# A change to a kernel

A Trainium2 kernel in raw Bass. Each change is traced through the code before it is run; then its result is given, and at the end why.

## The inputs

From the reference program:

~~~python
kernel_name = 'mk_macaron_d1_jaxref_r8_ab15b7'
~~~

The reference program's inputs, by name, type and shape:

~~~text
L0_attn_x: float32 [32, 256, 128]
L0_attn_Wqkv: float32 [384, 128]
L0_attn_bqkv: float32 [384]
L0_attn_Wout: float32 [128, 128]
L0_attn_bout: float32 [128]
L0_attn_proj: float32 [16, 8, 64]
L0_ffn_W1: float32 [128, 512]
L0_ffn_b1: float32 [512]
L0_ffn_W2: float32 [512, 128]
L0_ffn_b2: float32 [128]
L0_ffn_ln_gamma: float32 [128]
L0_ffn_ln_beta: float32 [128]
L0_ffn_Wr: float32 [128, 8]
L0_ffn_br: float32 [8]
~~~

## The kernel

This version passes the check below. Parts that the changes do not touch are left out, as marked.

~~~python
import math
from contextlib import ExitStack
import concourse.bass as bass
from concourse import mybir
F32 = mybir.dt.float32
F16 = mybir.dt.float16
F32R = mybir.dt.float32r
I32 = mybir.dt.int32
ALU = mybir.AluOpType
ACT = mybir.ActivationFunctionType
AX_X = mybir.AxisListType.X
P = 128
# ... lines 13 to 16 left out
class Steps:
    def __init__(self, eng, sem, before):
        self.eng, self.sem, self.before, self.n = eng, sem, before, 0
    def __call__(self, ins):
        self.n += 1
        ins.then_inc(self.sem, 1)
        self.eng.wait_ge(self.sem, self.before + self.n)
def macaron_kernel(nc, x_in, Wqkv, bqkv, Wout, bout, proj, W1, b1, W2, b2, gamma, beta, Wr, br, out):
    B, S, C = x_in.shape
    H, D, M = proj.shape
    FF = W1.shape[1]
    E = Wr.shape[1]
    G = B * S // P
    SUB = 4
    T = SUB * P
    NT = G // SUB
    NSEQ = T // S
    FC = FF // P
# ... lines 35 to 37 left out
    HG = 4
    GROUPS = H // HG
# ... lines 40 to 42 left out
    COPIES = P // (HG * D)
    VW = 32
# ... lines 45 to 48 left out
    with ExitStack() as ctx:
        def sb(name, shape, dt=F32):
            return ctx.enter_context(nc.sbuf_tensor(name, shape, dt))
        def bank(name):
            return ctx.enter_context(nc.psum_tensor(name, [P, 512], F32))
        def sem(name):
            return ctx.enter_context(nc.semaphore(name))
        x = sb("x_all", [P, G, C])
        ident = sb("ident", [P, P])
        causal = sb("causal", [P, AW])
        w1 = [sb("w1_clean", [P, FC, P]), sb("w1_perturbed", [P, FC, P])]
        w2 = [sb("w2_clean", [P, FC, P]), sb("w2_perturbed", [P, FC, P])]
        b1c = [sb("b1_clean", [P, FC]), sb("b1_perturbed", [P, FC])]
        b2c = [sb("b2_clean", [P, 1]), sb("b2_perturbed", [P, 1])]
# ... lines 63 to 78 left out
        w1h = [sb("w1h_clean", [P, FC, P], F32R), sb("w1h_perturbed", [P, FC, P], F32R)]
        w1l = [sb("w1l_clean", [P, FC, P], F32R), sb("w1l_perturbed", [P, FC, P], F32R)]
        wr_g = sb("wr_g", [P, VW])
        beta_wide = sb("beta_wide", [P, P])
        wr_l = sb("wr_l", [P, E])
        logit_b = sb("logit_b", [P, E])
        BITS = 31
        mag = [sb("abs_w1", [P, FF]), sb("abs_w2", [P, FF])]
        ab1 = sb("abs_b1", [P, FC])
        ab2 = sb("abs_b2", [P, 1])
        ab1_row = sb("abs_b1_row", [P, FF])
        ab2_row = sb("abs_b2_row", [P, C])
# ... lines 91 to 97 stand in the diff
        keep = [sb(f"keep{g}", [P, 2], I32) for g in range(2)]
        cnt = [sb(f"cnt{g}", [P, 2], F16) for g in range(2)]
        bits = sb("bits", [P, BITS], I32)
        bits_f = sb("bits_f", [P, BITS])
        n_less = sb("n_less", [P, FC + 1])
        n_more = sb("n_more", [P, FC + 1])
        bn6 = sb("bn6", [P, SUB, 6])
        mv = sb("mean_var", [P, SUB, 2])
        minus_half = sb("minus_half", [P, SUB])
# ... lines 107 to 110 left out
        rstd = sb("rstd", [P, SUB])
        ratio = sb("ratio", [P, SUB])
        rstd2 = sb("rstd2", [P, SUB])
        xn = sb("xn", [P, SUB, C])
# ... lines 115 to 120 stand in the diff
        zmax = sb("zmax", [P, SUB])
        ez = sb("ez", [P, SUB, E])
        esum = sb("esum", [P, SUB])
        etot = sb("etot", [P, SUB])
        erec = sb("erec", [P, SUB])
# ... lines 126 to 136 stand in the diff
        rden = sb("rden", [P, SUB, HG])
        ctxn = sb("ctxn", [P, SUB, C])
        ctxnT = sb("ctxnT", [P, T])
# ... lines 140 to 146 stand in the diff
        L_BANK = bk[6]
        Q_BANK, KEY_BANK = bk[0], bk[1]
        S_BANK = [bk[2], bk[3], bk[4]]
        C_BANK = bk[5]
# ... lines 151 to 156 left out
        x_loaded = sem("x_loaded")
# ... lines 158 to 163 left out
        search_step = sem("search_step")
        mask_ready = sem("mask_ready")
        cnt_psum = sem("cnt_psum")
        cnt_ready = sem("cnt_ready")
        tot_ready = sem("tot_ready")
        b_loaded = sem("b_loaded")
# ... lines 170 to 173 left out
        weights_ready = sem("weights_ready")
# ... lines 175 to 179 left out
        xnT_psum = sem("xnT_psum")
        xnT_ready = sem("xnT_ready")
        xnTh_step = sem("xnTh_step")
        xnT_split = sem("xnT_split")
# ... lines 184 to 188 left out
        b_ready = sem("b_ready")
        ratio_step = sem("ratio_step")
        rstd2_ready = sem("rstd2_ready")
        logT_psum = sem("logT_psum")
        logT_ready = sem("logT_ready")
# ... lines 194 to 199 stand in the diff
        hid_ready = sem("hid_ready")
        hid_used = sem("hid_used")
        y_ready = sem("y_ready")
        ytok_psum = sem("ytok_psum")
        y_added = sem("y_added")
# ... lines 205 to 225 left out
        N_W, N_COLS, N_B, N_X = 3, 7 + COPIES * HG, FC + 3, 5
# ... lines 227 to 229 left out
        def _(sp):
# ... lines 231 to 255 left out
            with sp.Fori(0, NT) as i:
                sp.wait_ge(y_added, 2 * (i + NT) + 3)
                sp.dma_start(out_dram[:, bass.ds(i * SUB, SUB), :], x[:, bass.ds(i * SUB, SUB), :]).then_inc(stored, 16)
            sp.wait_ge(stored, 16 * NT)
        @block.scalar
        def _(act):
            column = lambda v: v.rearrange("(f a) -> f a", a=1)
            row = lambda v, n: v.rearrange("(a c) -> a c", a=1).to_broadcast([P, n])
            for c in range(FC):
                act.dma_start(b1c[0][:, c:c + 1], column(b1[c * P:(c + 1) * P])).then_inc(b_loaded, 16)
            act.dma_start(b2c[0][:, :], column(b2)).then_inc(b_loaded, 16)
            act.dma_start(ab1_row[:, :], row(b1, FF)).then_inc(b_loaded, 16)
            act.dma_start(ab2_row[:, :], row(b2, C)).then_inc(b_loaded, 16)
            for a in range(2):
                act.dma_start(bqk_sb[:, a:a + 1], column(bqkv[a * C:(a + 1) * C])).then_inc(cols_loaded, 16)
            act.dma_start(gamma_sb[:, :], column(gamma)).then_inc(cols_loaded, 16)
            act.dma_start(beta_sb[:, :], column(beta)).then_inc(cols_loaded, 16)
            act.dma_start(bv_rows[:, :], row(bqkv[2 * C:3 * C], C)).then_inc(cols_loaded, 16)
            act.dma_start(bout_rows[:, :], row(bout, C)).then_inc(cols_loaded, 16)
            act.dma_start(br_rows[:, :], row(br, E)).then_inc(cols_loaded, 16)
            def xnT_copy(n):
                act.wait_ge(xnT_psum, n + 1)
                nc.scalar.copy(xnT[:, :], X_BANK[:, :]).then_inc(xnT_ready, 1)
# ... lines 279 to 286 stand in the diff
                    if k >= 4:
                        act.wait_ge(hid_used, K2 * t + k - 3)
                    nc.scalar.activation(hid[k % 4][:, :], H_BANK[k % 3][:, :], ACT.Gelu_apprx_tanh,
                                         bias=b1c[e][:, c:c + 1]).then_inc(hid_ready, 1)
                    if k == 1:
                        act.wait_ge(logT_psum, t + 1)
                        nc.scalar.copy(logT[:, :], L_BANK[:, 0:P]).then_inc(logT_ready, 1)
                    if k == 5:
                        act.wait_ge(hid_used, K2 * t + FC)
                        nc.scalar.activation(yT[0][:, :], Y_BANK[0][:, :], ACT.Identity,
                                             bias=b2c[0][:, 0:1]).then_inc(y_ready, 1)
# ... lines 298 to 303 stand in the diff
                    if p >= 2 and a == 0:
                        act.wait_ge(score_psum, COMBOS * i + 4 * (p - 1))
                    nc.scalar.activation(dst[p % 2][:, :], src[:, :], ACT.Relu).then_inc(feat_ready, 1)
            def qk_high(i, a):
# ... lines 308 to 311 left out
                nc.scalar.activation(qk_part[0][:, a, :], X_BANK[:, :], ACT.Identity,
                                     bias=bqk_sb[:, a:a + 1]).then_inc(qk_high_ready, 1)
            def ctx_copy(i, g):
                act.wait_ge(aw_used, BATCHES * i + NSEQ * (g + 1))
                nc.scalar.copy(ctxT[g % 2][:, :], C_BANK[:, :]).then_inc(ctxT_ready, 1)
            def ctxn_copy(i):
                act.wait_ge(ctxnT_psum, i + 1)
                nc.scalar.copy(ctxnT[:, :], T_BANK[:, :]).then_inc(ctxnT_ready, 1)
            def attn_body(i, n, first, last):
# ... lines 321 to 328 left out
                    if p in (5, 6) and not last:
                        qk_high(i + 1, p - 5)
                if not last:
                    features(i + 1, 0)
# ... lines 333 to 342 stand in the diff
            nc.scalar.copy(wout_t[:, :], bk[0][:, P:2 * P]).then_inc(setup_copied, 1)
# ... lines 344 to 352 stand in the diff
            features(0, 0)
            attn_body(0, NT, True, False)
            with act.Fori(1, NT - 1) as i:
                attn_body(i, i + NT, False, False)
# ... lines 357 to 361 left out
        def _(pool):
            nc.gpsimd.memset(proj_copies[:, :], 0.0).then_inc(proj_zeroed, 1)
            nc.gpsimd.memset(ident[:, :], 0.0).then_inc(const_step, 1)
            nc.gpsimd.memset(causal[:, :], 1.0).then_inc(const_step, 1)
            nc.gpsimd.memset(v_aug[:, :, :, :], 0.0).then_inc(const_step, 1)
            nc.gpsimd.memset(wr_g[:, :], 0.0).then_inc(const_step, 1)
            nc.gpsimd.memset(minus_half[:, :], -0.5).then_inc(const_step, 1)
            nc.gpsimd.memset(eps_tile[:, :], EPS).then_inc(const_step, 1)
            nc.gpsimd.memset(two[:, :, :], 2.0).then_inc(const_step, 1)
            nc.gpsimd.memset(ones16[:, :], 1.0).then_inc(const_step, 1)
# ... lines 372 to 378 left out
            nc.gpsimd.memset(v_aug[:, :, :, D:D + 1], 1.0).then_inc(const_step, 1)
            pool.wait_ge(const_step, 12)
            nc.gpsimd.memset(etot[:, :], 0.0).then_inc(const_ready, 1)
            nc.gpsimd.memset(erec[:, :], 0.0).then_inc(y_added, 1)
            for b in range(BITS):
                nc.gpsimd.memset(bits[:, b:b + 1], 1 << (BITS - 1 - b))
                last = nc.gpsimd.memset(bits_f[:, b:b + 1], float(1 << (BITS - 1 - b)))
            last.then_inc(bits_ready, 1)
            def rstd_pow(n):
                pool.wait_ge(stats_ready, n + 1)
# ... lines 389 to 403 stand in the diff
                xt = x[:, bass.ds(i * SUB, SUB), :]
                nc.gpsimd.tensor_tensor(xt, xt, bout_rows[:, :].unsqueeze(1).to_broadcast([P, SUB, C]),
                                        ALU.add).then_inc(bout_added, 1)
                rstd_pow(n + 1)
            rstd_pow(0)
            pool.wait_ge(w1_loaded, 16)
            nc.gpsimd.tensor_copy(w1h[0][:, :, :], w1[0][:, :, :]).then_inc(w1h_ready, 1)
            pool.wait_ge(w1h_ready, 1)
            nc.gpsimd.tensor_tensor(w1l[0][:, :, :], w1[0][:, :, :], w1h[0][:, :, :].bitcast(F32),
                                    ALU.subtract).then_inc(clean_ready, 1)
# ... lines 414 to 416 left out
            low = slice(P // 2, P)
            nc.gpsimd.tensor_tensor(proj_parts[low, :], proj_copies[low, :], proj_parts[low, :].bitcast(F32),
                                    ALU.subtract).then_inc(feat_w_ready, 1)
            pool.wait_ge(feat_w_ready, 1)
# ... lines 421 to 428 stand in the diff
                ffn_body(i + NT, i + 2 * NT)
        @block.vector
        def _(dve):
# ... lines 432 to 434 left out
            def magnitude(dst, src):
                return V.tensor_scalar(dst.bitcast(I32), src.bitcast(I32), 0x7FFFFFFF, None, ALU.bitwise_and)
# ... lines 437 to 443 left out
            def compare(g):
                for col in range(2):
                    last = V.tensor_scalar(below[g][:, col, :], mag[g][:, :], trial[g][:, col:col + 1].bitcast(F32),
                                           None, ALU.is_lt)
                last.then_inc(mask_ready, 1)
# ... lines 449 to 455 stand in the diff
                for g in range(SUB):
                    V.bn_stats(bn6[:, g, :], x[:, bass.ds(tile * SUB + g, 1), :]).then_inc(stats_step, 1)
                dve.wait_ge(stats_step, SUB * (n + 1))
                V.memset(spare[:, :], 0.0)
# ... lines 460 to 465 stand in the diff
            step = Steps(dve, search_step, 0)
# ... lines 467 to 496 stand in the diff
                    xt = x[:, bass.ds(tile * SUB + g, 1), :]
# ... lines 498 to 510 stand in the diff
                step(V.tensor_reduce(zmax[:, :], z[:, :, :], AX_X, ALU.max))
                V.tensor_tensor(z[:, :, :], z[:, :, :], zmax[:, :].unsqueeze(2).to_broadcast([P, SUB, E]),
# ... lines 513 to 527 stand in the diff
            def scores_masked(i, m, first):
                dve.wait_ge(score_psum, COMBOS * i + m + 1)
                g, b = m // (2 * HG), m // 2 % 2
                if g >= 2 or not first:
                    dve.wait_ge(aw_used, BATCHES * i + NSEQ * (g - 2) + b + 1)
                V.tensor_tensor(aw[m % AW_BUFS][:, :], S_BANK[m % 3][:, 0:AW], causal[:, :], ALU.mult).then_inc(aw_ready, 1)
            def ctx_normalised(i, g):
                dve.wait_ge(ctok_psum, GROUPS * i + g + 1)
                raw = T_BANK[:, :].rearrange("p (s j w) -> p s j w", s=SUB, j=HG)
                step = Steps(dve, norm_ctx_step, 2 * (GROUPS * i + g))
# ... lines 538 to 540 left out
                V.tensor_tensor(part, raw[:, :, :, 0:D], rden[:, :, :].unsqueeze(3).to_broadcast([P, SUB, HG, D]),
                                ALU.mult).then_inc(ctxn_ready, 1)
            def attn_finished(i, tile):
                dve.wait_ge(attn_psum, i + 1)
                dve.wait_ge(bout_added, i + 1)
                xt = x[:, bass.ds(tile * SUB, SUB), :]
                V.tensor_tensor(xt, X_BANK[:, :].rearrange("p (s c) -> p s c", s=SUB), xt, ALU.add).then_inc(attn_added, 1)
            def qk_low(i, a):
                dve.wait_ge(qk_high_ready, 2 * i + a + 1)
                V.scalar_tensor_tensor(out=qk_part[1][:, a, :], in0=X_BANK[:, :], scalar=bqk_sb[:, a:a + 1],
                                       in1=qk_part[0][:, a, :].bitcast(F32), op0=ALU.add,
                                       op1=ALU.subtract).then_inc(qk_low_ready, 1)
# ... lines 553 to 559 left out
            def attn_body(i, n, following, before, last):
                first = before is None
                for s in range(STEPS):
# ... lines 563 to 572 left out
                    if s == 5:
                        dve.wait_ge(xnT_psum, n + 1)
# ... lines 575 to 585 left out
            setup(V.tensor_scalar(wr_g[:, 0:E], wr_sb[:, :], gamma_sb[:, 0:1], LOG2E, ALU.mult, ALU.mult))
            setup(V.tensor_scalar(wr_l[:, :], wr_sb[:, :], LOG2E, None, ALU.mult))
            setup(V.tensor_copy(beta_wide[:, :], beta_sb[:, 0:1].to_broadcast([P, P])))
            split_xnT(0)
# ... lines 590 to 595 stand in the diff
                step(V.tensor_scalar(top, clean, SCALE, None, ALU.mult))
                step(V.scalar_tensor_tensor(out=bot, in0=bot, scalar=-1.0, in1=top, op0=ALU.max, op1=ALU.mult))
                step(V.tensor_tensor(pert, clean, bot, ALU.add))
            def perturb_matrix(g, w):
                step(V.tensor_scalar(mask_top[:, :], mag[g][:, :], found[g][:, 1:2].bitcast(F32), None, ALU.is_ge))
                step(V.tensor_scalar(mask_bot[:, :], mag[g][:, :], found[g][:, 0:1].bitcast(F32), None, ALU.is_le))
                perturb(mask_top[:, :], mask_bot[:, :], w[0][:, :, :].rearrange(flat), w[1][:, :, :].rearrange(flat))
            perturb_matrix(0, w1)
            V.tensor_copy(w1h[1][:, :, :], w1[1][:, :, :]).then_inc(w1h_p_ready, 1)
            dve.wait_ge(w1h_p_ready, 1)
# ... lines 606 to 619 stand in the diff
                step(V.tensor_scalar(mask_top[:, 0:w], n_more[:, cols], float(few), None, ALU.is_le))
# ... lines 621 to 631 stand in the diff
            with dve.Fori(1, NT - 1) as i:
                attn_body(i, i + NT, i + 1, i - 1, False)
            attn_body(NT - 1, 2 * NT - 1, 0, NT - 2, True)
            ctx_normalised(NT - 1, GROUPS - 1)
            attn_finished(NT - 1, NT - 1)
            ffn_body(NT, 2 * NT, 0, 1, None)
            with dve.Fori(1, NT) as i:
                ffn_body(i + NT, i + 2 * NT, i, (i + 1) % NT, i - 1)
            add_expert(2 * NT - 1, 1, NT - 1)
        @block.tensor
# ... lines 642 to 657 stand in the diff
                    last = nc.tensor.transpose(X_BANK[:, g * P:(g + 1) * P], xn[:, g, :], ident[:, :])
                last.then_inc(xnT_psum, 1)
            def mm3(dst, wh, wl):
                mm(dst, wh, xnTh[:, :], start=True, stop=False)
                mm(dst, wh, xnTl[:, :], start=False, stop=False)
                return mm(dst, wl, xnTh[:, :], start=False, stop=True)
            def y_transposed(t, e):
                pe.wait_ge(y_ready, 2 * t + e + 1)
                pe.wait_ge(y_added, 2 * t + e + 1)
                for g in range(SUB):
# ... lines 668 to 673 stand in the diff
                    if k >= 3:
                        pe.wait_ge(hid_ready, K2 * t + k - 2)
                    mm3(H_BANK[k % 3][:, :], w1h[e][:, c, :], w1l[e][:, c, :]).then_inc(hid_psum, 1)
                def output(k):
                    e, c = divmod(k, FC)
                    pe.wait_ge(hid_ready, K2 * t + k + 1)
                    last = mm(Y_BANK[e][:, :], w2[e][:, c, :], hid[k % 4][:, :], start=(c == 0), stop=(c == FC - 1))
                    last.then_inc(hid_used, 1)
# ... lines 682 to 691 stand in the diff
                output(0)
# ... lines 693 to 703 stand in the diff
                    if k == 6:
                        y_transposed(t, 0)
                output(6)
                output(7)
# ... lines 708 to 760 left out
            def context(i, g, b):
# ... lines 762 to 766 left out
                for half in range(2):
                    for j in (1, 2, 3, 0):
# ... lines 769 to 771 left out
                        if half == 0:
                            mm(C_BANK[rows, b * S:(b + 1) * S], keys, scored[:, 0:S], start=True, stop=False,
                               tile_position=(0, j * VW))
# ... lines 775 to 778 left out
            def attn_body(i, n, first, last):
                for s in range(STEPS):
# ... lines 781 to 804 left out
                    if s == 9 and not last:
                        pe.wait_ge(xnT_split, n + 2)
# ... lines 807 to 819 left out
            for a in range(2):
                last = nc.tensor.transpose(bk[0][:, (2 + a) * P:(3 + a) * P], wqkv_sb[:, a, :], ident[:, :])
            last.then_inc(setup_psum, 1)
            pe.wait_ge(setup_step, 7)
            mm(bk[1][:, 64:64 + E], beta_wide[:, :], wr_l[:, :], start=True, stop=True).then_inc(logit_b_psum, 1)
# ... lines 825 to 834 stand in the diff
            qk_projected(0, 0)
            qk_projected(0, 1)
            features(0, 0, True)
            v_projected(0)
# ... lines 839 to 852 left out
def kernel(**inputs):
# ... lines 854 to 862 left out
    shape = arrays["in_L0_attn_x"].shape
# ... lines 864 to 867 left out
~~~

## The check

Each version is built for the chip and then run in the instruction-level simulator with its race detector on. The run must end, and the outputs must be finite and agree with the reference within bounds. A version can fail by a data race, a semaphore race, a deadlock, NaN or inf, wrong values, a read of memory that it has not written, or a refusal by the build. The simulator fills memory that was never written with NaN and refuses most reads of bytes that still belong to an earlier tile.

## Change 1, to the kernel above

~~~diff
--- before.py
+++ after.py
@@ -91,7 +91,7 @@
         below = [sb(f"below{g}", [P, 2, FF], F16) for g in range(2)]
         mask_top = sb("mask_top", [P, FF])
         mask_bot = sb("mask_bot", [P, FF])
-        junk = sb("junk", [P, FF])
+        compared = sb("compared", [P, 2, FC + 1, FF], F16)
         ones16 = sb("ones16", [P, P], F16)
         found = [sb(f"found{g}", [P, 2], I32) for g in range(2)]
         trial = [sb(f"trial{g}", [P, 2], I32) for g in range(2)]
@@ -115,6 +115,11 @@
         xnT = sb("xnT", [P, T])
         xnTh = sb("xnTh", [P, T], F32R)
         xnTl = sb("xnTl", [P, T], F32R)
+        v_aug = sb("v_aug", [P, SUB, H, VW])
+        z_all = sb("z_all", [P, G, E])
+        zmax_all = sb("zmax_all", [P, G])
+        ez_all = sb("ez_all", [P, G, E])
+        rstd2_all = sb("rstd2_all", [P, G])
         two = sb("two", [P, SUB, E])
         logT = sb("logT", [P, P])
         z = sb("z", [P, SUB, E])
@@ -126,11 +131,13 @@
         prob = sb("prob", [P, 2, SUB])
         hid = [sb(f"hid{i}", [P, T]) for i in range(4)]
         yT = [sb(f"yT{i}", [P, T]) for i in range(2)]
+        with ExitStack() as first_ffn:
+            xnT_all = first_ffn.enter_context(nc.sbuf_tensor("xnT_all", [P, NT, T], F32))
+            ytok_all = first_ffn.enter_context(nc.sbuf_tensor("ytok_all", [P, NT, SUB, C], F32))
         qk_part = [sb("qk_high", [P, 2, T], F32R), sb("qk_low", [P, 2, T], F32R)]
         qk_stack = sb("qk_stack", [P, 2, GROUPS, T], F32R)
         qf = [sb(f"qf{i}", [P, T]) for i in range(2)]
         kf = [sb(f"kf{i}", [P, T]) for i in range(2)]
-        v_aug = sb("v_aug", [P, SUB, H, VW])
         aw = [sb(f"aw{i}", [P, AW]) for i in range(AW_BUFS)]
         ctxT = [sb(f"ctxT{i}", [P, T]) for i in range(2)]
         den = sb("den", [P, SUB, HG])
@@ -140,7 +147,8 @@
         bk = [bank(f"bank{i}") for i in range(8)]
         X_BANK = bk[7]
         CNT_BANK = [bk[4], bk[5]]
-        TOT_BANK = [bk[6], bk[7]]
+        TOT = 4
+        TOK_BANK = bk[2]
         H_BANK = [bk[0], bk[1], bk[2]]
         Y_BANK = [bk[3], bk[4]]
         YTOK_BANK = bk[5]
@@ -194,6 +202,14 @@
         z_psum = sem("z_psum")
         z_step = sem("z_step")
         z_ready = sem("z_ready")
+        z_raw_ready = sem("z_raw_ready")
+        z_all_step = sem("z_all_step")
+        z_all_ready = sem("z_all_ready")
+        xnT_kept = sem("xnT_kept")
+        ytok_kept = sem("ytok_kept")
+        again_step = sem("again_step")
+        xnT_split_again = sem("xnT_split_again")
+        bias_step = sem("bias_step")
         ez_ready = sem("ez_ready")
         prob_step = sem("prob_step")
         hid_psum = sem("hid_psum")
@@ -279,8 +295,6 @@
             def ffn_body(t, n):
                 for k in range(K2):
                     e, c = divmod(k, FC)
-                    if k == FC and isinstance(t, int) and t == 0:
-                        act.wait_ge(b_ready, 1)
                     if k == 6:
                         xnT_copy(n + 1)
                     act.wait_ge(hid_psum, K2 * t + k + 1)
@@ -298,6 +312,49 @@
                 act.wait_ge(hid_used, K2 * (t + 1))
                 nc.scalar.activation(yT[1][:, :], Y_BANK[1][:, :], ACT.Identity,
                                      bias=b2c[1][:, 0:1]).then_inc(y_ready, 1)
+            def cnt_copy(b, g):
+                act.wait_ge(cnt_psum, 2 * b + g + 1)
+                nc.scalar.copy(cnt[g][:, :], CNT_BANK[g][:, 0:2]).then_inc(cnt_ready, 1)
+            def ytok_keep(t):
+                act.wait_ge(ytok_psum, t + 1)
+                nc.scalar.copy(ytok_all[:, bass.ds(t, 1), :, :], TOK_BANK[:, :]).then_inc(ytok_kept, 1)
+            def gelu(e, q, k):
+                act.wait_ge(hid_psum, q + k + 1)
+                if e == 1 or not isinstance(q, int):
+                    act.wait_ge(hid_used, q + k - 3)
+                nc.scalar.activation(hid[k][:, :], H_BANK[k % (3 if e else 2)][:, :], ACT.Gelu_apprx_tanh,
+                                     bias=b1c[e][:, k:k + 1]).then_inc(hid_ready, 1)
+            def clean_body(t, first, last):
+                gelu(0, FC * t, 0)
+                gelu(0, FC * t, 1)
+                act.wait_ge(logT_psum, t + 1)
+                nc.scalar.copy(logT[:, :], L_BANK[:, 0:P]).then_inc(logT_ready, 1)
+                if not last:
+                    cnt_copy(2 * t + 1, 0)
+                if not first:
+                    ytok_keep(t - 1)
+                gelu(0, FC * t, 2)
+                act.wait_ge(z_psum, t + 1)
+                nc.scalar.copy(z_all[:, bass.ds(t * SUB, SUB), :],
+                               L_BANK[:, P:2 * P].rearrange("p (g w) -> p g w", g=SUB)[:, :, 0:E]).then_inc(z_raw_ready, 1)
+                if not last:
+                    cnt_copy(2 * t + 1, 1)
+                gelu(0, FC * t, 3)
+                if not last:
+                    cnt_copy(2 * t + 2, 0)
+                    act.wait_ge(xnT_kept, t + 1)
+                    xnT_copy(t + 1)
+                    cnt_copy(2 * t + 2, 1)
+                act.wait_ge(hid_used, FC * (t + 1))
+                nc.scalar.activation(yT[0][:, :], Y_BANK[0][:, :], ACT.Identity, bias=b2c[0][:, 0:1]).then_inc(y_ready, 1)
+            def perturbed_body(t, last):
+                for k in range(FC):
+                    gelu(1, FC * (t + NT), k)
+                if last:
+                    act.wait_ge(xnT_kept, NT)
+                    xnT_copy(NT)
+                act.wait_ge(hid_used, FC * (t + NT + 1))
+                nc.scalar.activation(yT[1][:, :], Y_BANK[1][:, :], ACT.Identity, bias=b2c[1][:, 0:1]).then_inc(y_ready, 1)
             def features(i, p):
                 for a, (src, dst) in enumerate(((Q_BANK, qf), (KEY_BANK, kf))):
                     act.wait_ge(feat_psum, 2 * PAIRS * i + 2 * p + a + 1)
@@ -333,10 +390,6 @@
                 ctx_copy(i, GROUPS - 1)
             act.wait_ge(b_loaded, 16 * N_B)
             nc.scalar.activation(gelu_warm[:, :], b2c[0][:, :], ACT.Gelu_apprx_tanh)
-            with act.Fori(0, BITS) as b:
-                for g in range(2):
-                    act.wait_ge(cnt_psum, 2 * b + g + 1)
-                    nc.scalar.copy(cnt[g][:, :], CNT_BANK[g][:, 0:2]).then_inc(cnt_ready, 1)
             xnT_copy(0)
             act.wait_ge(setup_psum, 1)
             nc.scalar.copy(wv_t[:, :], bk[0][:, 0:P]).then_inc(setup_copied, 1)
@@ -344,9 +397,17 @@
             qk_cols = bk[0][:, 2 * P:4 * P].rearrange("p (a o) -> p a o", a=2)
             nc.scalar.copy(wqk_h[:, :, :], qk_cols).then_inc(setup_copied, 1)
             nc.scalar.copy(wqk_t[:, :, :], qk_cols).then_inc(setup_copied, 1)
-            ffn_body(0, 0)
-            with act.Fori(1, NT) as i:
-                ffn_body(i, i)
+            for g in range(2):
+                cnt_copy(0, g)
+            clean_body(0, True, False)
+            with act.Fori(1, NT - 1) as i:
+                clean_body(i, False, False)
+            clean_body(NT - 1, False, True)
+            ytok_keep(NT - 1)
+            act.wait_ge(b_ready, 1)
+            with act.Fori(0, NT - 1) as i:
+                perturbed_body(i, False)
+            perturbed_body(NT - 1, True)
             act.wait_ge(cols_loaded, 16 * N_COLS)
             qk_high(0, 0)
             qk_high(0, 1)
@@ -389,15 +450,17 @@
                 step = Steps(pool, norm_step, 1 * n)
                 step(nc.gpsimd.tensor_tensor(var_eps[:, :], mv[:, :, 1], eps_tile[:, :], ALU.add))
                 nc.gpsimd.tensor_tensor(rstd[:, :], var_eps[:, :], minus_half[:, :], ALU.pow).then_inc(rstd_ready, 1)
-            def ffn_body(t, n):
+            def second_norm(t, n, dst):
                 pool.wait_ge(rstd_ready, n + 1)
                 step = Steps(pool, ratio_step, 3 * t)
                 step(nc.gpsimd.tensor_tensor(ratio[:, :], mv[:, :, 1], rstd[:, :], ALU.mult))
                 step(nc.gpsimd.tensor_tensor(ratio[:, :], ratio[:, :], rstd[:, :], ALU.mult))
                 step(nc.gpsimd.tensor_tensor(ratio[:, :], ratio[:, :], eps_tile[:, :], ALU.add))
-                nc.gpsimd.tensor_tensor(rstd2[:, :], ratio[:, :], minus_half[:, :], ALU.pow).then_inc(rstd2_ready, 1)
+                nc.gpsimd.tensor_tensor(dst, ratio[:, :], minus_half[:, :], ALU.pow).then_inc(rstd2_ready, 1)
+            def ffn_body(t, n):
+                second_norm(t, n, rstd2[:, :])
                 rstd_pow(n + 1)
-                pool.wait_ge(z_ready, t + 1)
+                pool.wait_ge(z_ready, t - NT + 1)
                 nc.gpsimd.tensor_tensor(ez[:, :, :], two[:, :, :], z[:, :, :], ALU.pow).then_inc(ez_ready, 1)
             def attn_body(i, n):
                 pool.wait_ge(xn_ready, n + 1)
@@ -421,8 +484,20 @@
             pool.wait_ge(setup_copied, 4)
             nc.gpsimd.tensor_tensor(wqk_l[:, :, :], wqk_t[:, :, :], wqk_h[:, :, :].bitcast(F32),
                                     ALU.subtract).then_inc(feat_w_ready, 1)
+            def keep_xnT(t):
+                pool.wait_ge(xnT_ready, t + 1)
+                nc.gpsimd.tensor_copy(xnT_all[:, bass.ds(t, 1), :], xnT[:, :]).then_inc(xnT_kept, 1)
+            with pool.Fori(0, NT - 1) as i:
+                second_norm(i, i, rstd2_all[:, bass.ds(i * SUB, SUB)])
+                keep_xnT(i)
+                rstd_pow(i + 1)
+            keep_xnT(NT - 1)
+            second_norm(NT - 1, NT - 1, rstd2_all[:, (NT - 1) * SUB:NT * SUB])
+            pool.wait_ge(z_all_ready, 1)
             with pool.Fori(0, NT) as i:
-                ffn_body(i, i)
+                nc.gpsimd.tensor_tensor(ez_all[:, bass.ds(i * SUB, SUB), :], two[:, :, :],
+                                        z_all[:, bass.ds(i * SUB, SUB), :], ALU.pow).then_inc(ez_ready, 1)
+            rstd_pow(NT)
             with pool.Fori(0, NT) as i:
                 attn_body(i, i + NT)
             with pool.Fori(0, NT) as i:
@@ -449,7 +524,7 @@
             def accept(g, b, before):
                 dve.wait_ge(tot_ready, before + 1)
                 for col, most in enumerate((changed(C * FF) - 1, C * FF - changed(C * FF))):
-                    last = V.tensor_scalar(keep[g][:, col:col + 1], TOT_BANK[g][:, col:col + 1], float(most),
+                    last = V.tensor_scalar(keep[g][:, col:col + 1], CNT_BANK[g][:, TOT + col:TOT + col + 1], float(most),
                                            bits_f[:, bass.ds(b, 1)], ALU.is_le, ALU.mult)
                 return last
             def stats(n, tile):
@@ -460,6 +535,15 @@
                 for g in range(SUB):
                     last = V.bn_aggr(mv[:, g, :], bn6[:, g, :])
                 last.then_inc(stats_ready, 1)
+            dve.wait_ge(b_loaded, 16 * N_B)
+            for dst, src in ((ab1, b1c[0]), (ab2, b2c[0]), (ab1_row, ab1_row), (ab2_row, ab2_row)):
+                magnitude(dst[:, :], src[:, :]).then_inc(bias_step, 1)
+            dve.wait_ge(bias_step, 4)
+            for c in range(FC + 1):
+                one, every = (ab1[:, c:c + 1], ab1_row) if c < FC else (ab2[:, 0:1], ab2_row)
+                for way, (n_, op) in enumerate(((n_less, ALU.is_lt), (n_more, ALU.is_gt))):
+                    V.tensor_scalar(compared[:, way, c, 0:every.shape[1]], every[:, :], one, None, op, ALU.add,
+                                    accum_out=n_[:, c:c + 1]).then_inc(bias_step, 1)
             dve.wait_ge(x0_loaded, 16)
             stats(0, 0)
             dve.wait_ge(bits_ready, 1)
@@ -467,30 +551,31 @@
             for g in range(2):
                 step(V.tensor_tensor(trial[g][:, :], found[g][:, :], bits[:, 0:1].to_broadcast([P, 2]), ALU.bitwise_or))
                 compare(g)
-            with dve.Fori(1, BITS) as b:
-                step = Steps(dve, search_step, 6 * (b - 1) + 2)
+            def search_round(b, g):
+                step = Steps(dve, search_step, 6 * (b - 1) + 2 + 3 * g)
+                step(accept(g, b - 1, 2 * (b - 1) + g))
+                step(V.scalar_tensor_tensor(out=trial[g][:, :], in0=keep[g][:, :], scalar=bits[:, bass.ds(b, 1)],
+                                            in1=found[g][:, :], op0=ALU.bitwise_or, op1=ALU.bitwise_or))
+                compare(g)
+                V.tensor_tensor(found[g][:, :], found[g][:, :], keep[g][:, :], ALU.bitwise_or).then_inc(search_step, 1)
+            def search_end():
+                step = Steps(dve, search_step, 6 * (BITS - 1) + 2)
                 for g in range(2):
-                    step(accept(g, b - 1, 2 * (b - 1) + g))
-                    step(V.scalar_tensor_tensor(out=trial[g][:, :], in0=keep[g][:, :], scalar=bits[:, bass.ds(b, 1)],
-                                                in1=found[g][:, :], op0=ALU.bitwise_or, op1=ALU.bitwise_or))
-                    compare(g)
-                    step.n += 1
-                    V.tensor_tensor(found[g][:, :], found[g][:, :], keep[g][:, :], ALU.bitwise_or).then_inc(search_step, 1)
-            step = Steps(dve, search_step, 6 * (BITS - 1) + 2)
-            for g in range(2):
-                step(accept(g, BITS - 1, 2 * (BITS - 1) + g))
-                step(V.tensor_tensor(found[g][:, :], found[g][:, :], keep[g][:, :], ALU.bitwise_or))
+                    step(accept(g, BITS - 1, 2 * (BITS - 1) + g))
+                    step(V.tensor_tensor(found[g][:, :], found[g][:, :], keep[g][:, :], ALU.bitwise_or))
             def normalise(n, tile):
                 dve.wait_ge(rstd_ready, n + 1)
                 for g in range(SUB):
                     last = V.tensor_scalar(xn[:, g, :], x[:, bass.ds(tile * SUB + g, 1), :], mv[:, g, 0:1],
                                            rstd[:, g:g + 1], ALU.subtract, ALU.mult)
                 last.then_inc(xn_ready, 1)
+            def split(src, step, count, split_ready):
+                V.tensor_copy(xnTh[:, :], src).then_inc(step, 1)
+                dve.wait_ge(step, count)
+                V.tensor_tensor(xnTl[:, :], src, xnTh[:, :].bitcast(F32), ALU.subtract).then_inc(split_ready, 1)
             def split_xnT(n):
                 dve.wait_ge(xnT_ready, n + 1)
-                V.tensor_copy(xnTh[:, :], xnT[:, :]).then_inc(xnTh_step, 1)
-                dve.wait_ge(xnTh_step, n + 1)
-                V.tensor_tensor(xnTl[:, :], xnT[:, :], xnTh[:, :].bitcast(F32), ALU.subtract).then_inc(xnT_split, 1)
+                split(xnT[:, :], xnTh_step, n + 1, xnT_split)
             def add_expert(t, e, tile):
                 dve.wait_ge(ytok_psum, 2 * t + e + 1)
                 for g in range(SUB):
@@ -498,13 +583,72 @@
                     last = V.scalar_tensor_tensor(out=xt, in0=YTOK_BANK[:, g * P:(g + 1) * P],
                                                   scalar=prob[:, e, g:g + 1], in1=xt, op0=ALU.mult, op1=ALU.add)
                 last.then_inc(y_added, 1)
+            def probabilities(t, powers):
+                dve.wait_ge(ez_ready, t + 1)
+                step = Steps(dve, prob_step, 4 * t)
+                step(V.tensor_reduce(esum[:, :], powers[:, :, 1:E], AX_X, ALU.add))
+                step(V.tensor_tensor(etot[:, :], esum[:, :], powers[:, :, 0], ALU.add))
+                step(V.reciprocal(erec[:, :], etot[:, :]))
+                V.scalar_tensor_tensor(out=prob[:, 0, :], in0=powers[:, :, 0], scalar=0.5, in1=erec[:, :],
+                                       op0=ALU.mult, op1=ALU.mult)
+                step(V.scalar_tensor_tensor(out=prob[:, 1, :], in0=esum[:, :], scalar=0.5, in1=erec[:, :],
+                                            op0=ALU.mult, op1=ALU.mult))
+            def clean_body(t):
+                search_round(2 * t + 1, 0)
+                dve.wait_ge(rstd2_ready, t + 1)
+                stats(t + 1, t + 1)
+                search_round(2 * t + 1, 1)
+                dve.wait_ge(xnT_psum, t + 1)
+                normalise(t + 1, t + 1)
+                search_round(2 * t + 2, 0)
+                search_round(2 * t + 2, 1)
+                dve.wait_ge(hid_psum, FC * (t + 1))
+                split_xnT(t + 1)
+            def logits_shifted():
+                dve.wait_ge(z_raw_ready, NT)
+                dve.wait_ge(rstd2_ready, NT)
+                step = Steps(dve, z_all_step, 0)
+                za = z_all[:, :, :]
+                step(V.tensor_tensor(za, za, rstd2_all[:, :].unsqueeze(2).to_broadcast([P, G, E]), ALU.mult))
+                step(V.tensor_tensor(za, za, logit_b[:, :].unsqueeze(1).to_broadcast([P, G, E]), ALU.add))
+                step(V.tensor_reduce(zmax_all[:, :], za, AX_X, ALU.max))
+                V.tensor_tensor(za, za, zmax_all[:, :].unsqueeze(2).to_broadcast([P, G, E]),
+                                ALU.subtract).then_inc(z_all_ready, 1)
+            def split_again(t):
+                split(xnT_all[:, bass.ds(t, 1), :].rearrange("p a t -> p (a t)"), again_step, t + 1, xnT_split_again)
+            def add_perturbed(t):
+                dve.wait_ge(ytok_psum, NT + t + 1)
+                for g in range(SUB):
+                    xt = x[:, bass.ds(t * SUB + g, 1), :]
+                    last = V.scalar_tensor_tensor(out=xt, in0=YTOK_BANK[:, g * P:(g + 1) * P],
+                                                  scalar=prob[:, 1, g:g + 1], in1=xt, op0=ALU.mult, op1=ALU.add)
+                last.then_inc(y_added, 1)
+            def perturbed_body(t, first, last):
+                if not first:
+                    add_perturbed(t - 1)
+                if last:
+                    stats(NT, 0)
+                probabilities(t, ez_all[:, bass.ds(t * SUB, SUB), :])
+                if last:
+                    dve.wait_ge(xnT_psum, NT)
+                    normalise(NT, 0)
+                dve.wait_ge(hid_psum, FC * (t + NT + 1))
+                if last:
+                    split_xnT(NT)
+                else:
+                    split_again(t + 1)
+                for g in range(SUB):
+                    xt = x[:, bass.ds(t * SUB + g, 1), :]
+                    done = V.scalar_tensor_tensor(out=xt, in0=ytok_all[:, bass.ds(t, 1), g, :],
+                                                  scalar=prob[:, 0, g:g + 1], in1=xt, op0=ALU.mult, op1=ALU.add)
+                done.then_inc(y_added, 1)
             def ffn_body(t, n, tile, following, before):
                 if before is not None:
                     add_expert(t - 1, 1, before)
                 dve.wait_ge(rstd2_ready, t + 1)
                 stats(n + 1, following)
                 dve.wait_ge(z_psum, t + 1)
-                step = Steps(dve, z_step, 3 * t)
+                step = Steps(dve, z_step, 3 * (t - NT))
                 raw = L_BANK[:, P:2 * P].rearrange("p (g w) -> p g w", g=SUB)[:, :, 0:E]
                 step(V.tensor_tensor(z[:, :, :], raw, rstd2[:, :].unsqueeze(2).to_broadcast([P, SUB, E]), ALU.mult))
                 step(V.tensor_tensor(z[:, :, :], z[:, :, :], logit_b[:, :].unsqueeze(1).to_broadcast([P, SUB, E]), ALU.add))
@@ -513,15 +657,7 @@
                                 ALU.subtract).then_inc(z_ready, 1)
                 dve.wait_ge(xnT_psum, n + 1)
                 normalise(n + 1, following)
-                dve.wait_ge(ez_ready, t + 1)
-                step = Steps(dve, prob_step, 4 * t)
-                step(V.tensor_reduce(esum[:, :], ez[:, :, 1:E], AX_X, ALU.add))
-                step(V.tensor_tensor(etot[:, :], esum[:, :], ez[:, :, 0], ALU.add))
-                step(V.reciprocal(erec[:, :], etot[:, :]))
-                V.scalar_tensor_tensor(out=prob[:, 0, :], in0=ez[:, :, 0], scalar=0.5, in1=erec[:, :],
-                                       op0=ALU.mult, op1=ALU.mult)
-                step(V.scalar_tensor_tensor(out=prob[:, 1, :], in0=esum[:, :], scalar=0.5, in1=erec[:, :],
-                                            op0=ALU.mult, op1=ALU.mult))
+                probabilities(t, ez[:, :, :])
                 dve.wait_ge(hid_psum, K2 * (t + 1))
                 split_xnT(n + 1)
                 add_expert(t, 0, tile)
@@ -590,6 +726,10 @@
             dve.wait_ge(logit_b_psum, 1)
             V.scalar_tensor_tensor(out=logit_b[:, :], in0=br_rows[:, :], scalar=LOG2E, in1=bk[1][:, 64:64 + E],
                                    op0=ALU.mult, op1=ALU.add).then_inc(logit_b_copied, 1)
+            dve.wait_ge(x_loaded, 16 * N_X)
+            with dve.Fori(0, NT - 1) as i:
+                clean_body(i)
+            search_end()
             step = Steps(dve, perturb_step, 0)
             def perturb(top, bot, clean, pert):
                 step(V.scalar_tensor_tensor(out=bot, in0=top, scalar=-2.0, in1=bot, op0=ALU.mult, op1=ALU.add))
@@ -606,14 +746,7 @@
             V.tensor_tensor(w1l[1][:, :, :], w1[1][:, :, :], w1h[1][:, :, :].bitcast(F32), ALU.subtract).then_inc(weights_ready, 1)
             perturb_matrix(1, w2)
             V.memset(spare[:, :], 0.0).then_inc(weights_ready, 1)
-            dve.wait_ge(b_loaded, 16 * N_B)
-            for dst, src in ((ab1, b1c[0]), (ab2, b2c[0]), (ab1_row, ab1_row), (ab2_row, ab2_row)):
-                step(magnitude(dst[:, :], src[:, :]))
-            for c in range(FC + 1):
-                one, every = (ab1[:, c:c + 1], ab1_row) if c < FC else (ab2[:, 0:1], ab2_row)
-                for n_, op in ((n_less, ALU.is_lt), (n_more, ALU.is_gt)):
-                    step(V.tensor_scalar(junk[:, 0:every.shape[1]], every[:, :], one, None, op, ALU.add,
-                                         accum_out=n_[:, c:c + 1]))
+            dve.wait_ge(bias_step, 4 + 2 * (FC + 1))
             for cols, clean, pert, n_b in ((slice(0, FC), b1c[0], b1c[1], FF), (slice(FC, FC + 1), b2c[0], b2c[1], C)):
                 w = clean.shape[1]
                 few = changed(n_b) - 1
@@ -621,11 +754,14 @@
                 step(V.tensor_scalar(mask_bot[:, 0:w], n_less[:, cols], float(few), None, ALU.is_le))
                 perturb(mask_top[:, 0:w], mask_bot[:, 0:w], clean[:, :], pert[:, :])
             V.memset(spare[:, :], 0.0).then_inc(b_ready, 1)
-            dve.wait_ge(x_loaded, 16 * N_X)
-            ffn_body(0, 0, 0, 1, None)
-            with dve.Fori(1, NT) as i:
-                ffn_body(i, i, i, (i + 1) % NT, i - 1)
-            add_expert(NT - 1, 1, NT - 1)
+            dve.wait_ge(hid_psum, FC * NT)
+            split_again(0)
+            logits_shifted()
+            perturbed_body(0, True, False)
+            with dve.Fori(1, NT - 1) as i:
+                perturbed_body(i, False, False)
+            perturbed_body(NT - 1, False, True)
+            add_perturbed(NT - 1)
             qk_low(0, 0)
             qk_low(0, 1)
             attn_body(0, NT, 1, None, False)
@@ -642,16 +778,16 @@
         def _(pe):
             mm = nc.tensor.matmul
             pe.wait_ge(const_ready, 1)
-            with pe.Fori(0, BITS) as b:
-                for g in range(2):
-                    pe.wait_ge(mask_ready, 2 * b + g + 1)
-                    for col in range(2):
-                        for c in range(FC):
-                            last = mm(CNT_BANK[g][:, col:col + 1], below[g][:, col, c * P:(c + 1) * P],
-                                      ones16[:, 0:1], start=(c == 0), stop=(c == FC - 1))
-                    last.then_inc(cnt_psum, 1)
-                    pe.wait_ge(cnt_ready, 2 * b + g + 1)
-                    mm(TOT_BANK[g][:, 0:2], ones16[:, :], cnt[g][:, :], start=True, stop=True).then_inc(tot_ready, 1)
+            def count(b, g):
+                pe.wait_ge(mask_ready, 2 * b + g + 1)
+                for col in range(2):
+                    for c in range(FC):
+                        last = mm(CNT_BANK[g][:, col:col + 1], below[g][:, col, c * P:(c + 1) * P],
+                                  ones16[:, 0:1], start=(c == 0), stop=(c == FC - 1))
+                last.then_inc(cnt_psum, 1)
+            def total(b, g):
+                pe.wait_ge(cnt_ready, 2 * b + g + 1)
+                mm(CNT_BANK[g][:, TOT:TOT + 2], ones16[:, :], cnt[g][:, :], start=True, stop=True).then_inc(tot_ready, 1)
             def xn_transposed(n):
                 pe.wait_ge(xn_ready, n + 1)
                 for g in range(SUB):
@@ -668,6 +804,81 @@
                     last = nc.tensor.transpose(YTOK_BANK[:, g * P:(g + 1) * P], yT[e][:, g * P:(g + 1) * P],
                                                ident[:, :])
                 last.then_inc(ytok_psum, 1)
+            def logits():
+                for g in range(SUB):
+                    last = mm(L_BANK[g * VW:(g + 1) * VW, 0:P], wr_g[:, :], xnT[:, g * P:(g + 1) * P], start=True,
+                              stop=True, tile_position=(0, g * VW))
+                last.then_inc(logT_psum, 1)
+            def clean_transposed(t):
+                pe.wait_ge(y_ready, t + 1)
+                for g in range(SUB):
+                    last = nc.tensor.transpose(TOK_BANK[:, g * P:(g + 1) * P], yT[0][:, g * P:(g + 1) * P], ident[:, :])
+                last.then_inc(ytok_psum, 1)
+            def clean_body(t, first, last):
+                def hidden(k):
+                    if k >= 2:
+                        pe.wait_ge(hid_ready, FC * t + k - 1)
+                    mm3(H_BANK[k % 2][:, :], w1h[0][:, k, :], w1l[0][:, k, :]).then_inc(hid_psum, 1)
+                def output(k):
+                    pe.wait_ge(hid_ready, FC * t + k + 1)
+                    mm(Y_BANK[0][:, :], w2[0][:, k, :], hid[k][:, :], start=(k == 0), stop=(k == FC - 1)).then_inc(hid_used, 1)
+                pe.wait_ge(xnT_split, t + 1)
+                hidden(0)
+                hidden(1)
+                logits()
+                if not last:
+                    count(2 * t + 1, 0)
+                if not first:
+                    clean_transposed(t - 1)
+                hidden(2)
+                if not last:
+                    total(2 * t + 1, 0)
+                pe.wait_ge(logT_ready, t + 1)
+                nc.tensor.transpose(L_BANK[:, P:2 * P], logT[:, :], ident[:, :]).then_inc(z_psum, 1)
+                output(0)
+                if not last:
+                    count(2 * t + 1, 1)
+                hidden(3)
+                if not last:
+                    total(2 * t + 1, 1)
+                output(1)
+                if not last:
+                    count(2 * t + 2, 0)
+                    xn_transposed(t + 1)
+                    total(2 * t + 2, 0)
+                output(2)
+                if not last:
+                    count(2 * t + 2, 1)
+                output(3)
+                if not last:
+                    total(2 * t + 2, 1)
+            def perturbed_body(t, first, last):
+                def hidden(k):
+                    if k == 3:
+                        pe.wait_ge(hid_ready, FC * (t + NT) + 1)
+                    mm3(H_BANK[k % 3][:, :], w1h[1][:, k, :], w1l[1][:, k, :]).then_inc(hid_psum, 1)
+                def output(k):
+                    pe.wait_ge(hid_ready, FC * (t + NT) + k + 1)
+                    mm(Y_BANK[1][:, :], w2[1][:, k, :], hid[k][:, :], start=(k == 0), stop=(k == FC - 1)).then_inc(hid_used, 1)
+                pe.wait_ge(xnT_split_again, t + 1)
+                hidden(0)
+                hidden(1)
+                if not first:
+                    perturbed_transposed(t - 1)
+                hidden(2)
+                output(0)
+                hidden(3)
+                output(1)
+                if last:
+                    xn_transposed(NT)
+                output(2)
+                output(3)
+            def perturbed_transposed(t):
+                pe.wait_ge(y_ready, NT + t + 1)
+                pe.wait_ge(y_added, 2 * t + 1)
+                for g in range(SUB):
+                    last = nc.tensor.transpose(YTOK_BANK[:, g * P:(g + 1) * P], yT[1][:, g * P:(g + 1) * P], ident[:, :])
+                last.then_inc(ytok_psum, 1)
             def ffn_body(t, n, first):
                 def hidden(k):
                     e, c = divmod(k, FC)
@@ -682,10 +893,7 @@
                 pe.wait_ge(xnT_split, n + 1)
                 hidden(0)
                 hidden(1)
-                for g in range(SUB):
-                    last = mm(L_BANK[g * VW:(g + 1) * VW, 0:P], wr_g[:, :], xnT[:, g * P:(g + 1) * P],
-                              start=True, stop=True, tile_position=(0, g * VW))
-                last.then_inc(logT_psum, 1)
+                logits()
                 if not first:
                     y_transposed(t - 1, 1)
                 hidden(2)
@@ -693,11 +901,7 @@
                 pe.wait_ge(logT_ready, t + 1)
                 nc.tensor.transpose(L_BANK[:, P:2 * P], logT[:, :], ident[:, :]).then_inc(z_psum, 1)
                 for k in range(3, K2):
-                    if k == FC and isinstance(t, int) and t == 0:
-                        pe.wait_ge(weights_ready, 1)
                     hidden(k)
-                    if k == 6 and isinstance(t, int) and t == 0:
-                        pe.wait_ge(weights_ready, 2)
                     if k == 5:
                         xn_transposed(n + 1)
                     output(k - 2)
@@ -825,10 +1029,21 @@
             pe.wait_ge(clean_ready, 1)
             pe.wait_ge(setup_copied, 4)
             pe.wait_ge(logit_b_copied, 1)
-            ffn_body(0, 0, True)
-            with pe.Fori(1, NT) as i:
-                ffn_body(i, i, False)
-            y_transposed(NT - 1, 1)
+            for g in range(2):
+                count(0, g)
+                total(0, g)
+            clean_body(0, True, False)
+            with pe.Fori(1, NT - 1) as i:
+                clean_body(i, False, False)
+            clean_body(NT - 1, False, True)
+            clean_transposed(NT - 1)
+            pe.wait_ge(weights_ready, 2)
+            pe.wait_ge(ytok_kept, NT)
+            perturbed_body(0, True, False)
+            with pe.Fori(1, NT - 1) as i:
+                perturbed_body(i, False, False)
+            perturbed_body(NT - 1, False, True)
+            perturbed_transposed(NT - 1)
             pe.wait_ge(y_added, 2 * NT + 1)
             pe.wait_ge(feat_w_ready, 2)
             pe.wait_ge(xnT_split, NT + 1)
~~~

### Trace

1. The diff, in its order.
 - Buffers: `junk` goes and `compared` [P,2,FC+1,FF] F16 comes. `v_aug` moves up. New are `z_all`, `zmax_all`, `ez_all`, `rstd2_all`, and `xnT_all` and `ytok_all` in a closed inner ExitStack, so later tensors may take their bytes.
 - Banks: totals move into `CNT_BANK` columns 4:6; `TOK_BANK` is bk[2].
 - Eight semaphores are added.
 - ACT: the count loop and first FFN become `clean_body`, `perturbed_body`, `cnt_copy`, `ytok_keep`, `gelu`.
 - Pool: `second_norm`, `keep_xnT`, and a power loop over `z_all`.
 - DVE: bias ranks move early, search rounds go inside `clean_body`, then `logits_shifted`, `split_again`, `perturbed_body`, `add_perturbed`.
 - PE: `count`/`total`, clean and perturbed bodies, and `perturbed_transposed` on YTOK_BANK.

2. Sizes. Four `hid` buffers indexed by k < FC and `K2` handling up to k = 7 give FC = 4, FF = 512. `clean_body` runs NT-1 times with two rounds each and must cover rounds 1..30, so NT = 16 and T = 512. `xnT_all` and `ytok_all` take 32 KiB each. The full space sum cannot be formed because declarations are left out.

3. Search counts. Initial trials give search_step 2. Each `search_round(b, g)` adds 3 from base `6 * (b - 1) + 2 + 3 * g`. Round 1 ends at 8, round 2 starts at 8, round 30 ends at 182, and `search_end` starts at 6*30+2 = 182. At t = 0 the rounds are 1 and 2; at t = 7, 15 and 16; at t = 14, 29 and 30. The unwaited `found` update is covered by the next accept's wait on a higher count. `search_end` waits tot_ready 61 and 62, produced by `total(30, g)`. This closes.

4. CNT_BANK sharing. Does the next count collide with DVE reading the total? `count(b+1, g)` waits `mask_ready`, incremented by the compare after `step(accept(...))` has waited. `total` waits `cnt_ready`, so ACT has finished its read. `start=True` clears bits, not data, by the Trainium skill's PSUM page, so no total in the bank is damaged. Closed.

5. Is there a deadlock in a middle trip, t = 7? DVE does round 15 for g = 0, stats after rstd2_ready 8, round 15 for g = 1, normalise, then round 16. PE runs hidden 0 and 1, logits, `count(15, 0)`, hidden 2, `total(15, 0)`. ACT runs gelu 0 and 1, logT, `cnt_copy(15, 0)`, `ytok_keep(6)`, gelu 2. PE's `clean_transposed(6)` needs y_ready 7 from ACT's previous body. Pool's `keep_xnT(7)` needs xnT_ready 8, already met before PE enters this body, and then runs `rstd_pow(8)` after DVE's stats. `count(16, 0)` follows DVE's normalise, and its copy precedes ACT's xnT copy. DVE's final split waits for that copy. Every producer precedes its consumer; no cycle.

6. Bank and buffer reuse in the clean phase.
 - hidden(2) waits hid_ready 4t+1, so bank 0 is read; output(3) waits 4t+4 before the next hidden(0).
 - `gelu` skips the hid_used wait at integer t = 15, but the previous ACT body ended with `act.wait_ge(hid_used, FC * (t + 1))`.
 - `xnT_copy(t+1)` waits xnT_kept and xnT_psum; logits' reads are covered by ACT's logT_psum wait.
 - TOK_BANK in bk[2] is read before the next y_ready in ACT's strict FIFO, and PE waits `ytok_kept, NT` before the three-bank phase.

 These close.

7. Aliased storage. Could `qk_part` overwrite `xnT_all` too early? PE waits `y_added, 2 * NT + 1` before projecting: one from the Pool memset and 32 from DVE, 33 in all, so all reads have ended. `v_aug`, set early by Pool, was moved outside the overlay. Other early writers of later tensors are not visible in the printed lines.

8. Continuity of the shared counters. hid_psum ends at 64+64 = K2*16; ytok_psum and y_ready at 32; z_psum, logT_psum, ez_ready and rstd2_ready at 16; ratio_step at 48. The second FFN uses t from 16. `z_step` and `z_ready` are not used in the first phase and are rebased by `t - NT`. All agree.

9. Same-engine dependencies on DVE. The Trainium skill's VectorE page states that DRAIN does not make a same-engine read-after-write safe. `Steps`, and the waits after bn_stats and after the split's first copy, follow this. New places: bias ranks wait bias_step 4, then 14; `split` waits its copy; `logits_shifted` steps each operation; `probabilities` steps through 4t+4. These close.

10. Is the residual `x` ordered between its two additions? `perturbed_body(t)` ends with four writes of `out=xt` on tile t and `done.then_inc(y_added, 1)`. The next body begins with `add_perturbed(t)`, which reads the same tile as `in1=xt` and writes it again. Its only wait is `dve.wait_ge(ytok_psum, NT + t + 1)`. That increment comes from `perturbed_transposed(t)`, which waits `y_ready, NT + t + 1` and `y_added, 2 * t + 1`.

11. y_added by hand. The memset gives 1. done(0) gives 2, add_perturbed(0) 3, done(1) 4, add_perturbed(1) 5. In general add_perturbed(t-1) gives 2t+1 and done(t) gives 2t+2. At t = 0 PE waits only 1; at t = 7 it waits 15 while done(7) gives 16; at t = 15 it waits 31 while done(15) gives 32. The wait frees YTOK_BANK from the preceding tile but never includes the clean addition to the current tile.

12. Does another chain include it? y_ready comes from ACT, after hid_used from PE, neither of which depends on done(t). PE enters the next body on xnT_split_again t+2, which DVE increments before the `done` writes. At t = 15 no later split exists. The removed `y_transposed(t, 1)` path waited `y_added, 2 * t + 2`, exactly the clean addition, so the old order was by semaphore. Here the four writes of x are followed by reads of the same bytes with no wait that covers them.

13. Could distance save it? Group 0 is written, then groups 1 to 3, before group 0 is read again. The VectorE page notes that an intervening operation removed the measured staleness. That is an observed timing, whereas a race detector looks for an ordering edge, and none is printed. Numerical results would probably be right.

14. Remaining places. `split_again(15)` reads Pool's last kept tile after `rstd2_ready, NT`, issued behind `keep_xnT(15)` on the same Pool queue with the same partition split. `stats(NT, 0)` reads tile 0, whose additions ended many waits earlier. The F16 `compared` output holds 0 or 1 and its accumulation goes to fp32 `n_less` or `n_more`; the Trainium skill does not say that this is refused.

15. The one fault found is certain in the instruction stream on every trip: `add_perturbed(t)` reads and rewrites tile t of `x` after `done(t)` wrote it, with a semaphore chain one count short. Deadlock, values and bank reuse closed. The forecast is a data race report on `x`. The remaining doubt is whether the detector takes this queue's program order as enough.

Verdict before the run: it fails with a data race (chance of passing: 22 in 100).

### Result

The version failed with a data race.

~~~text
RaceCondition: Single-core race (core 0)
READ(x_all) without proper synchronization with prior op WRITE(x_all) which is DVE instruction #676, but this READ is only synchronized with DVE instructions through #675.
Prior Instruction I-1268 : DVE TensorScalarPtr out=[dt.float32@x_all_set:[[8192, 128], [1, 128]]] in=[dt.float32@ytok_all_set:[[8192, 128], [1, 128]], dt.float32@prob_set:[[8, 128], [1, 1]], dt.float32@x_all_set:[[8192, 128], [1, 128]]] op0=AluOpType.mult reverse0=False op1=AluOpType.add reverse1=False apply_transpose=False is_tensor_scalar_addr=False is_scalar_tensor_tensor=True is_tensor_tensor_scan=False negate_second_output=False 
Current Instruction I-1290 : DVE TensorScalarPtr out=[dt.float32@x_all_set:R[DVE_tmp_1288][[8192, 128], [1, 128]]] in=[dt.float32@bank5_set:[[512, 128], [1, 128]], dt.float32@prob_set+4:[[8, 128], [1, 1]], dt.float32@x_all_set:R[DVE_tmp_1288][[8192, 128], [1, 128]]] op0=AluOpType.mult reverse0=False op1=AluOpType.add reverse1=False apply_transpose=False is_tensor_scalar_addr=False is_scalar_tensor_tensor=True is_tensor_tensor_scan=False negate_second_output=False 
~~~

## Trying a fix

Steps 10 to 12 found this fault. Prior I-1268 (DVE #676) is the group 0 write of `perturbed_body(0)` through `ytok_all`; current I-1290 is the `bank5` read in `add_perturbed(0)`, synchronized only through #675. `perturbed_transposed(t)` must wait for count 2t+2, which includes `done`.

~~~diff
--- before.py
+++ after.py
@@ -876,5 +876,5 @@
             def perturbed_transposed(t):
                 pe.wait_ge(y_ready, NT + t + 1)
-                pe.wait_ge(y_added, 2 * t + 1)
+                pe.wait_ge(y_added, 2 * t + 2)
                 for g in range(SUB):
                     last = nc.tensor.transpose(YTOK_BANK[:, g * P:(g + 1) * P], yT[1][:, g * P:(g + 1) * P], ident[:, :])
~~~

The memset gives 1 and `done(t)` gives 2t+2, so the PE wait now covers the clean additions, and `ytok_psum` carries that order to DVE. It still frees bank5, since 2t+1 is included. No cycle appears: `done(t)` needs only the hidden products of body t, and `add_perturbed(t)` increments later. The last call waits for 32 and the next wait is 33. What remains is a hidden fault in the later phases, whose lines are partly left out. Chance of passing: 87 in 100.

The patched version passed the check.

The pass bears out the cause. The patch cures the fault, but gives up overlap: the transposes, which never touch `x`, now wait for `done(t)`. A DVE wait in `add_perturbed` would also do, so "must wait" is too strong. The READ is of `x_all`, not `bank5`. "needs only the hidden products" is false: `done(t)` also needs `ez_ready` and, for t above 0, `ytok_psum`. The patched version was not run on a chip.

## Why change 1 failed

The deciding rule, behind the message: on DVE, a read of what an earlier instruction of the same engine wrote needs a covering wait or an explicit drain, and queue order does not count. The Trainium skill's VectorE page agrees that the DRAIN after each operation does not make such a read safe. Before the change, `y_transposed(t, 1)` waited `y_added` 2t+2, which protected this addition.

On a chip, three DVE operations separate each write from its read; the VectorE page measured that one intervening operation removes staleness, in other operand forms. So probably only the checker objects (not run).

The trace in hindsight. The forecast was right, and steps 10 to 12 decided it. Recounted, search_step 182, `bias_step` 14, `y_added` 33 and `hid_psum` 128 hold, and the 8192 stride in the message fits 16 tiles of 4 by 128.

Step 9 has false words: "`logits_shifted` steps each operation". Three of its four are stepped; the last only increments `z_all_ready`.

The result settles step 15's doubt: the detector does not accept DVE queue order for a read after a write. The patched version's pass supports the closed steps on deadlock, reuse and `compared` for the simulator, and no early writer of the kind that step 7 left open was reported. Step 13's expectation of right numbers stays not run.

To carry over. When one compute operation reads what an earlier compute operation of the same engine wrote, with no explicit drain between them, recount the semaphore chain that reaches the second and check that it includes an increment by the first or by a later compute operation of that engine, not only one from before the write, such as the preceding tile's.
